# A change to a kernel

A Trainium2 kernel in Tile. Each change is traced through the code before it is run; then its result is given, and at the end why.

## The inputs

The reference program's inputs, by name, type and shape:

~~~text
x: float32 [2, 256, 512]
ctx_4096: float32 [2, 512, 512]
mask_1x1xSxS2_ff0: float32 [1, 1, 256, 512]
L0_xattn_x1_scale: float32 [1]
L0_xattn_x1_zp: float32 [1]
L0_xattn_x2_scale: float32 [1]
L0_xattn_x2_zp: float32 [1]
L0_ffn_router_w: float32 [512, 16]
L0_ffn_router_b: float32 [16]
L0_ffn_router_bias: float32 [16]
L0_ffn_ew1: float32 [16, 512, 128]
L0_ffn_eb1: float32 [16, 128]
L0_ffn_ew2: float32 [16, 512, 128]
L0_ffn_eb2: float32 [16, 128]
L0_ffn_ew3: float32 [16, 128, 512]
L0_ffn_eb3: float32 [16, 512]
L0_ffn_sw1: float32 [512, 256]
L0_ffn_sb1: float32 [256]
L0_ffn_sw2: float32 [512, 256]
L0_ffn_sb2: float32 [256]
L0_ffn_sw3: float32 [256, 512]
L0_ffn_sb3: float32 [512]
L1_xattn_q_proj_w: float32 [4096, 512]
L1_xattn_k_proj_w: float32 [1024, 512]
L1_xattn_v_proj_w: float32 [1024, 512]
L1_xattn_o_proj_w: float32 [512, 4096]
L1_xattn_q_norm_w: float32 [128]
L1_xattn_k_norm_w: float32 [128]
L1_ffn_A_w: float32 [512, 512]
L1_ffn_B_w: float32 [512, 512]
L1_ffn_Wq_w: float32 [16, 512]
L1_ffn_keys: float32 [64, 16]
~~~

## The kernel

This version passes the check below.

~~~python
from contextlib import ExitStack
import concourse.bass as bass
import concourse.tile as tile
from concourse import mybir
from concourse.masks import make_identity
from concourse._compat import with_exitstack
FP = mybir.dt.float32
BF = mybir.dt.bfloat16
I32 = mybir.dt.int32
AF = mybir.ActivationFunctionType
ALU = mybir.AluOpType
AX = mybir.AxisListType
P = 128
D = 512
KC = D // P
B, S, S2 = 2, 256, 512
NQ = P // 32
T = B * S
NT = T // P
M = B * S2 // P
NE, G, GE = 16, 4, 4
NX = NE + 2
NKV, REP, HD = 8, 4, 128
NL = 64
RANK = D // NL
RD = 16
LN_EPS = 1e-5
RMS_EPS = 1e-5
MAGIC = 12582912.0
BIG = 3.0e38
C_B1, C_B2, C_QN, C_KN = 0, NX, 2 * NX, 2 * NX + 1
@with_exitstack
def tile_fq_moe_xattn_lora(
    ctx: ExitStack,
    tc: tile.TileContext,
    x: bass.AP,
    cx: bass.AP,
    cxT: bass.AP,
    mask: bass.AP,
    fq: bass.AP,
    rw: bass.AP,
    rb: bass.AP,
    cols: bass.AP,
    wexp: bass.AP,
    b3: bass.AP,
    wkv: bass.AP,
    wqo: bass.AP,
    wab: bass.AP,
    wr: bass.AP,
    keysT: bass.AP,
    out: bass.AP,
):
    nc = tc.nc
    const = ctx.enter_context(tc.tile_pool(name="const", bufs=1))
    keep = ctx.enter_context(tc.tile_pool(name="keep", bufs=1))
    wring = ctx.enter_context(tc.tile_pool(name="wring", bufs=4))
    small = ctx.enter_context(tc.tile_pool(name="small", bufs=4))
    xwork = ctx.enter_context(tc.tile_pool(name="xwork", bufs=2))
    psa = ctx.enter_context(tc.tile_pool(name="psa", bufs=4, space=bass.MemoryType.PSUM))
    psb = ctx.enter_context(tc.tile_pool(name="psb", bufs=4, space=bass.MemoryType.PSUM))
    def bank_a(name):
        return psa.tile([P, 512], FP, tag="a", name=name)
    def bank_b(name):
        return psb.tile([P, 512], FP, tag="b", name=name)
    def weights(src, name):
        n = src.shape[1]
        t = wring.tile([P, 4, 512], FP, tag="w", name=name)
        nc.sync.dma_start(t[:, :n, :], src)
        return t
    ident = const.tile([P, P], FP, name="ident")
    make_identity(nc, ident)
    identb = const.tile([P, P], BF, name="identb")
    nc.gpsimd.tensor_copy(identb, ident)
    nhalf = const.tile([P, REP], FP, name="nhalf")
    nc.gpsimd.memset(nhalf, -0.5)
    fqs = const.tile([P, 4], FP, name="fqs")
    nc.scalar.dma_start(fqs, fq.partition_broadcast(P))
    onesb = const.tile([P, P], BF, name="onesb")
    nc.gpsimd.memset(onesb, 1.0)
    enum = const.tile([P, NE], FP, name="enum")
    nc.gpsimd.iota(
        enum, pattern=[[1, NE]], base=0, channel_multiplier=0, allow_small_or_imprecise_dtypes=True
    )
    pidx = const.tile([P, 1], FP, name="pidx")
    nc.gpsimd.iota(
        pidx, pattern=[[1, 1]], base=0, channel_multiplier=1, allow_small_or_imprecise_dtypes=True
    )
    sb3 = const.tile([P, D], FP, name="sb3")
    nc.gpsimd.dma_start(sb3, b3[NE : NE + 1, :].rearrange("a d -> (a d)").partition_broadcast(P))
    colv = const.tile([P, 2 * NX + 2], FP, name="colv")
    nc.gpsimd.dma_start(colv, cols)
    qkn = const.tile([P, 1], FP, name="qkn")
    nc.gpsimd.tensor_tensor(
        qkn, colv[:, C_QN : C_QN + 1], colv[:, C_KN : C_KN + 1], ALU.mult
    )
    moe = ctx.enter_context(ExitStack())
    rtp = moe.enter_context(tc.tile_pool(name="rtp", bufs=1))
    mwork = moe.enter_context(tc.tile_pool(name="mwork", bufs=3))
    wpick = moe.enter_context(tc.tile_pool(name="wpick", bufs=2))
    early = moe.enter_context(ExitStack())
    cbig = early.enter_context(tc.tile_pool(name="cbig", bufs=1))
    ework = early.enter_context(tc.tile_pool(name="ework", bufs=2))
    cwork = early.enter_context(tc.tile_pool(name="cwork", bufs=3))
    qwork = early.enter_context(tc.tile_pool(name="qwork", bufs=4))
    cT = cbig.tile([P, B, KC, S2], FP, tag="cT", name="cT")
    wk0 = wring.tile([P, KC, 512], FP, tag="w", name="wk0")
    xs = []
    for kc in range(KC):
        nc.sync.dma_start(cT[:, 0, kc, :], cxT[:, 0, kc, :])
        nc.scalar.dma_start(wk0[:, kc, :], wkv[0][:, kc, :])
        t = kc
        xt = keep.tile([P, D], FP, tag=f"x{t}", name=f"x{t}")
        nc.sync.dma_start(xt, x[t * P : (t + 1) * P, :])
        xs.append(xt)
    nc.sync.dma_start(cT[:, 1], cxT[:, 1])
    cts = []
    for m in range(M):
        ct = cwork.tile([P, D], FP, tag="ct", name=f"ct{m}")
        nc.sync.dma_start(ct, cx[m * P : (m + 1) * P, :])
        cts.append(ct)
    xnT = keep.tile([P, KC, T], FP, tag="xnT", name="xnT")
    kT = keep.tile([P, NQ, B, 2, KC, 4, 32], FP, tag="kT", name="kT")
    vv = keep.tile([P, M, NKV * HD], FP, tag="vv", name="vv")
    maskt = keep.tile([P, S // P, S2], FP, tag="mask", name="maskt")
    rfq = const.tile([P, 4], FP, name="rfq")
    nc.vector.reciprocal(rfq, fqs)
    def inv_sqrt(dst, src):
        n = src.shape[1]
        nc.gpsimd.tensor_tensor(dst, src, nhalf[:, :n], ALU.pow)
    def layernorm(dst, src):
        st = small.tile([P, nc.vector.BN_STATS_DIM], FP, tag="st", name="st")
        nc.vector.bn_stats(st, src)
        mv = small.tile([P, nc.vector.BN_AGGR_DIM], FP, tag="mv", name="mv")
        nc.vector.bn_aggr(mv, st)
        ve = small.tile([P, 1], FP, tag="ve", name="ve")
        nc.vector.tensor_scalar_add(ve, mv[:, 1:2], LN_EPS)
        rs = small.tile([P, 1], FP, tag="rs", name="rs")
        inv_sqrt(rs, ve)
        nc.vector.tensor_scalar(dst, src, mv[:, 0:1], rs, ALU.subtract, ALU.mult)
    def quantised(dst, src):
        nc.vector.tensor_scalar(src, src, 0.0, 255.0, ALU.max, ALU.min)
        nc.vector.tensor_scalar(dst, src, MAGIC, MAGIC + 128.0, ALU.add, ALU.subtract)
    def transposed(dst, src, name):
        pt = bank_b(name)
        n = dst.shape[1]
        for c in range(n):
            nc.tensor.transpose(pt[:, c * P : (c + 1) * P], src[:, c * P : (c + 1) * P], ident)
        nc.scalar.copy(dst, pt[:, : n * P].rearrange("p (c q) -> p c q", q=P))
    def context_product(c, w, m, name, bank=None):
        st = m % (S2 // P)
        ps = (bank or bank_a)(name)
        for kc in range(KC):
            nc.tensor.matmul(
                ps, lhsT=c[:, kc, st * P : (st + 1) * P], rhs=w[:, kc, :],
                start=(kc == 0), stop=(kc == KC - 1),
            )
        return ps
    def blocks_turned(z, src):
        nc.vector.transpose(z, src)
    def moved(engines, dst, z):
        for r in range(NQ):
            for a in range(NQ):
                w = (a + r) % NQ
                engines[a % len(engines)].dma_start(
                    dst[w * 32 : (w + 1) * 32, a], z[a * 32 : (a + 1) * 32, w]
                )
    xn_of = {}
    def normed(li, t):
        xn_of[t] = xwork.tile([P, D], FP, tag="xn", name=f"xn{li}_{t}")
        layernorm(xn_of[t], xs[t])
    def turned(li, t):
        transposed(xnT[:, :, t * P : (t + 1) * P], xn_of.pop(t), f"pxn{li}_{t}")
    def normed_and_transposed(li):
        for t in range(NT):
            normed(li, t)
            turned(li, t)
    fqd = const.tile([P, 8], FP, name="fqd")
    dd1, dd2, s12, s12d1, s12d2, call = (fqd[:, j : j + 1] for j in range(6))
    z_of = fqs.rearrange("p (k two) -> p k two", two=2)[:, :, 1]
    nc.gpsimd.tensor_scalar(fqd[:, 0:2], z_of, -1.0, 128.0, ALU.mult, ALU.add)
    nc.gpsimd.tensor_tensor(s12, fqs[:, 0:1], fqs[:, 2:3], ALU.mult)
    nc.gpsimd.tensor_scalar(fqd[:, 3:5], fqd[:, 0:2], s12, None, ALU.mult)
    nc.gpsimd.tensor_scalar(call, dd1, s12d2, float(D), ALU.mult, ALU.mult)
    zk = [
        vv[:, b * KC : (b + 1) * KC, 512:].rearrange("p w (m h j) -> p w m h j", m=KC, h=4)
        for b in range(B)
    ]
    def key_norm(hf, m, pk):
        sq = ework.tile([P, 4, HD], FP, tag="sq", name=f"ksq{hf}_{m}")
        nc.scalar.activation(sq, pk.rearrange("p (h d) -> p h d", d=HD), AF.Square)
        ss = small.tile([P, 4], FP, tag="kss", name=f"kss{hf}_{m}")
        nc.vector.tensor_reduce(ss, sq, AX.X, ALU.add)
        nc.vector.tensor_scalar(ss, ss, 1.0 / HD, RMS_EPS, ALU.mult, ALU.add)
        rk = small.tile([P, 4], FP, tag="krs", name=f"krs{hf}_{m}")
        inv_sqrt(rk, ss)
        kn = ework.tile([P, 4, HD], FP, tag="kn", name=f"kn{hf}_{m}")
        nc.vector.tensor_tensor(
            kn, pk.rearrange("p (h d) -> p h d", d=HD),
            rk.unsqueeze(2).to_broadcast([P, 4, HD]), ALU.mult,
        )
        b, mb = divmod(m, KC)
        blocks_turned(zk[b][:, :, mb].rearrange("p w h j -> p h w j"), kn.rearrange("p h d -> p (h d)"))
        if mb == KC - 1:
            dst = kT[:, :, b, hf].rearrange("p a m h j -> p a (m h j)")
            moved([nc.sync], dst, zk[b].rearrange("p w m h j -> p w (m h j)"))
            nc.scalar.mul(dst, dst, qkn)
    first = [bank_a(f"pk0_{m}") for m in range(M // B)]
    for kc in range(KC):
        for m, pk in enumerate(first):
            nc.tensor.matmul(
                pk, lhsT=cT[:, 0, kc, m * P : (m + 1) * P], rhs=wk0[:, kc, :],
                start=(kc == 0), stop=(kc == KC - 1),
            )
    q1T = cbig.tile([P, KC, T], BF, tag="q1T", name="q1T")
    rowq = const.tile([P, NT], FP, name="rowq")
    q1s = []
    for t in range(NT):
        xn = xwork.tile([P, D], FP, tag="xn", name=f"xn0_{t}")
        layernorm(xn, xs[t])
        nc.vector.tensor_scalar(xn, xn, rfq[:, 0:1], fqs[:, 1:2], ALU.mult, ALU.add)
        q1 = qwork.tile([P, D], BF, tag="q1", name=f"q1_{t}")
        quantised(q1, xn)
        junk = xwork.tile([P, D], BF, tag="junk", name=f"qjunk{t}", bufs=1)
        nc.scalar.activation(junk, q1, AF.Copy, accum_out=rowq[:, t : t + 1])
        q1s.append(q1)
    second = [context_product(cT[:, 1], wk0, m, f"pk0_{m}", bank_b) for m in (4, 5)]
    for m, pk in enumerate(first):
        key_norm(0, m, pk)
    for tt in range(NT // 2):
        pt = psb.tile([P, 2, D], BF, tag="b", name=f"pxq{tt}")
        for k in range(2):
            for c in range(KC):
                nc.tensor.transpose(
                    pt[:, k, c * P : (c + 1) * P], q1s[2 * tt + k][:, c * P : (c + 1) * P], identb
                )
        nc.scalar.copy(
            q1T[:, :, 2 * tt * P : (2 * tt + 2) * P].rearrange("p c (k q) -> p k c q", k=2),
            pt.rearrange("p k (c q) -> p k c q", q=P),
        )
    for m, pk in zip((4, 5), second):
        key_norm(0, m, pk)
    cq = cbig.tile([P, M, D], BF, tag="cq", name="cq")
    shift = const.tile([P, 1], FP, name="shift")
    nc.gpsimd.memset(shift, -(MAGIC + 128.0))
    rowc = const.tile([P, NT], FP, name="rowc")
    nc.vector.tensor_scalar(rowc, rowq, s12d2, call, ALU.mult, ALU.add)
    for b in range(B):
        for m in range(b * KC, (b + 1) * KC):
            ct = cts[m]
            nc.scalar.activation(ct, ct, AF.Relu, scale=rfq[:, 2:3], bias=fqs[:, 3:4])
            nc.vector.tensor_scalar(ct, ct, 255.0, MAGIC, ALU.min, ALU.add)
            nc.scalar.activation(cq[:, m, :], ct, AF.Identity, bias=shift)
        m = 6 + b
        key_norm(0, m, context_product(cT[:, 1], wk0, m, f"pk0_{m}"))
        pcol = bank_b(f"pcol{b}")
        for kc in range(KC):
            nc.tensor.matmul(
                pcol, lhsT=onesb, rhs=cq[:, b * KC + kc, :],
                start=(kc == 0), stop=(kc == KC - 1),
            )
        colc = xwork.tile([P, D], FP, tag="xn", name=f"colc{b}")
        nc.scalar.mul(colc, pcol, s12d1)
        for t in range(b * NT // B, (b + 1) * NT // B):
            nc.vector.scalar_tensor_tensor(
                xs[t], xs[t], rowc[:, t : t + 1], colc, ALU.add, ALU.add
            )
            po = bank_b(f"pfq{t}")
            for kc in range(KC):
                nc.tensor.matmul(
                    po, lhsT=q1T[:, kc, t * P : (t + 1) * P], rhs=cq[:, b * KC + kc, :],
                    start=(kc == 0), stop=(kc == KC - 1),
                )
            nc.vector.scalar_tensor_tensor(xs[t], po, s12, xs[t], ALU.mult, ALU.add)
    rws = const.tile([P, KC, NE], FP, name="rws")
    nc.sync.dma_start(rws, rw)
    rbs = const.tile([P, 2 * NE], FP, name="rbs")
    nc.sync.dma_start(rbs, rb.partition_broadcast(P))
    nc.sync.dma_start(maskt, mask.rearrange("(a p) s -> p a s", p=P))
    wrs = const.tile([P, KC, RD], FP, name="wrs")
    nc.sync.dma_start(wrs, wr)
    keyss = const.tile([RD, NL], FP, name="keyss")
    nc.sync.dma_start(keyss, keysT)
    before = rtp.tile([P, NE, NE], FP, name="before")
    nc.gpsimd.memset(before, 1.0)
    nc.gpsimd.affine_select(
        out=before, in_=before, compare_op=ALU.is_ge, fill=0.0,
        base=-1, pattern=[[1, NE], [-1, NE]], channel_multiplier=0,
    )
    normed_and_transposed(1)
    sc = rtp.tile([P, NT, NE], FP, name="sc")
    for t in range(NT):
        pl = bank_b(f"plog{t}")
        for kc in range(KC):
            nc.tensor.matmul(
                pl[:, :NE], lhsT=xnT[:, kc, t * P : (t + 1) * P], rhs=rws[:, kc, :],
                start=(kc == 0), stop=(kc == KC - 1),
            )
        lg = small.tile([P, NE], FP, tag="lg", name=f"lg{t}")
        nc.vector.tensor_add(lg, pl[:, :NE], rbs[:, :NE])
        nm = small.tile([P, 1], FP, tag="lnm", name=f"lnm{t}")
        nc.vector.tensor_reduce(nm, lg, AX.X, ALU.max, negate=True)
        sm = small.tile([P, 1], FP, tag="lsm", name=f"lsm{t}")
        nc.scalar.activation(lg, lg, AF.Exp, bias=nm, accum_out=sm)
        rs = small.tile([P, 1], FP, tag="lrs", name=f"lrs{t}")
        nc.vector.reciprocal(rs, sm)
        nc.vector.scalar_tensor_tensor(sc[:, t, :], lg, rs, rbs[:, NE:], ALU.mult, ALU.add)
    def ranks(vals, n, name):
        k = vals.shape[1]
        other = vals.unsqueeze(2).to_broadcast([P, k, n, n])
        own = vals.unsqueeze(3).to_broadcast([P, k, n, n])
        gt = rtp.tile([P, k, n, n], FP, tag="gt", name=f"gt{name}")
        eq = rtp.tile([P, k, n, n], FP, tag="eq", name=f"eq{name}")
        nc.vector.tensor_tensor(gt, other, own, ALU.is_gt)
        nc.vector.tensor_tensor(eq, other, own, ALU.is_equal)
        nc.vector.tensor_tensor(
            eq, eq, before[:, :n, :n].unsqueeze(1).to_broadcast([P, k, n, n]), ALU.mult
        )
        nc.vector.tensor_add(gt, gt, eq)
        rk = rtp.tile([P, k, n], FP, name=f"rank{name}")
        nc.vector.tensor_reduce(rk, gt, AX.X, ALU.add)
        return rk
    sc_g = sc.rearrange("p t (g k) -> p (t g) k", k=GE)
    gm = rtp.tile([P, NT, G], FP, name="gm")
    nc.vector.tensor_reduce(gm.rearrange("p t g -> p (t g)"), sc_g, AX.X, ALU.max)
    grank = ranks(gm, G, "g").rearrange("p t g -> p (t g)")
    gkeep = rtp.tile([P, NT * G], FP, name="gkeep")
    nc.vector.tensor_scalar(gkeep, grank, 2.0, None, ALU.is_lt)
    goff = rtp.tile([P, NT * G], FP, name="goff")
    nc.vector.tensor_scalar(goff, gkeep, BIG, BIG, ALU.mult, ALU.subtract)
    mk = rtp.tile([P, NT, NE], FP, name="mk")
    mk_g = mk.rearrange("p t (g k) -> p (t g) k", k=GE)
    nc.vector.tensor_tensor(
        mk_g, sc_g, gkeep.unsqueeze(2).to_broadcast([P, NT * G, GE]), ALU.mult
    )
    nc.vector.tensor_tensor(
        mk_g, mk_g, goff.unsqueeze(2).to_broadcast([P, NT * G, GE]), ALU.add
    )
    erank = ranks(mk, NE, "e")
    gate = rtp.tile([P, NT, NE], FP, name="gate")
    nc.vector.scalar_tensor_tensor(gate, erank, 2.0, sc, ALU.is_lt, ALU.mult)
    sel = rtp.tile([P, NT, NE], BF, name="sel")
    nc.vector.tensor_scalar(sel, erank, 2.0, None, ALU.is_lt)
    pcnt = bank_b("pcnt")
    nc.tensor.matmul(
        pcnt[:, : NT * NE], lhsT=onesb, rhs=sel.rearrange("p t e -> p (t e)"),
        start=True, stop=True,
    )
    cnt = rtp.tile([P, NE], FP, name="cnt")
    nc.vector.tensor_reduce(
        cnt, pcnt[:, : NT * NE].rearrange("p (t e) -> p e t", e=NE), AX.X, ALU.add
    )
    act = rtp.tile([P, 1, NE], FP, name="act")
    nc.vector.tensor_scalar(act[:, 0, :], cnt, 0.5, None, ALU.is_gt)
    arank = ranks(act, NE, "a")
    nactf = rtp.tile([P, 1], FP, name="nactf")
    nc.vector.tensor_reduce(nactf, act[:, 0, :], AX.X, ALU.add)
    nacti = rtp.tile([P, 1], I32, name="nacti")
    nc.vector.tensor_copy(nacti, nactf)
    def picked(pool, r, name):
        def looked_up(table, tag):
            junk = pool.tile([P, NE], FP, tag="junk", name=f"junk{tag}{name}")
            o = pool.tile([P, 1], FP, tag=tag, name=f"{tag}{name}")
            nc.vector.scalar_tensor_tensor(
                junk, arank[:, 0, :], r, table, ALU.is_equal, ALU.mult, accum_out=o
            )
            return o
        ef = looked_up(enum, "ef")
        ri = pool.tile([P, 2], I32, tag="ri", name=f"ri{name}")
        nc.vector.tensor_scalar(ri[:, 0:1], ef, float(P), pidx, ALU.mult, ALU.add)
        nc.vector.tensor_copy(ri[:, 1:2], ef)
        w = pool.tile([P, 3 * D], FP, tag="wd", name=f"wd{name}")
        nc.gpsimd.indirect_dma_start(
            out=w, out_offset=None, in_=wexp.rearrange("e p j d -> (e p) (j d)"),
            in_offset=bass.IndirectOffsetOnAxis(ap=ri[:, 0:1], axis=0),
        )
        bb = pool.tile([P, D], FP, tag="bb", name=f"bb{name}")
        nc.gpsimd.indirect_dma_start(
            out=bb, out_offset=None, in_=b3,
            in_offset=bass.IndirectOffsetOnAxis(ap=ri[:, 1:2], axis=0),
        )
        b1 = looked_up(colv[:, C_B1 : C_B1 + NE], "b1")
        b2 = looked_up(colv[:, C_B2 : C_B2 + NE], "b2")
        gs = [looked_up(gate[:, t, :], f"g{t}") for t in range(NT)]
        return w.rearrange("p (j d) -> p j d", d=D), bb, b1, b2, gs
    static = [picked(wpick, float(r), f"r{r}") for r in range(2)]
    for t in range(NT):
        nc.vector.tensor_add(xs[t], xs[t], sb3)
        for r in range(2):
            nc.vector.scalar_tensor_tensor(
                xs[t], static[r][1], static[r][4][t], xs[t], ALU.mult, ALU.add
            )
    w = weights(wkv[1], "wk1")
    for m in range(M):
        key_norm(1, m, context_product(cT[:, m * P // S2], w, m, f"pk1_{m}"))
    w = weights(wkv[2], "wv0")
    for m in range(M):
        pv = context_product(cT[:, m * P // S2], w, m, f"pv0_{m}")
        nc.scalar.copy(vv[:, m, :512], pv)
    early.close()
    def hidden(w, b1, b2, name):
        hs = []
        for j in range(2):
            ph = bank_b(f"ph{name}_{j}")
            for kc in range(KC):
                nc.tensor.matmul(
                    ph, lhsT=w[:, j, kc * P : (kc + 1) * P], rhs=xnT[:, kc, :],
                    start=(kc == 0), stop=(kc == KC - 1),
                )
            hs.append(ph)
        a = xwork.tile([P, T], FP, tag="xn", name=f"a{name}")
        nc.scalar.activation(a, hs[0], AF.Silu, bias=b1)
        h = mwork.tile([P, T], FP, tag="h", name=f"h{name}")
        nc.vector.scalar_tensor_tensor(h, hs[1], b2, a, ALU.add, ALU.mult)
        return h
    def put_out(ys, h, w3, start, stop):
        for t in range(NT):
            nc.tensor.matmul(
                ys[t], lhsT=h[:, t * P : (t + 1) * P], rhs=w3, start=start, stop=stop
            )
    def add_gated(ys, gs):
        for t in range(NT):
            nc.vector.scalar_tensor_tensor(xs[t], ys[t], gs[t], xs[t], ALU.mult, ALU.add)
    shared = []
    for j in range(2):
        e = NE + j
        w = weights(wexp[e], f"we{e}")
        shared.append((
            hidden(w, colv[:, C_B1 + e : C_B1 + e + 1], colv[:, C_B2 + e : C_B2 + e + 1], f"s{j}"),
            w,
        ))
    h0 = hidden(static[0][0], static[0][2], static[0][3], "r0")
    ys = [bank_a(f"ysh{t}") for t in range(NT)]
    for j, (h, w) in enumerate(shared):
        put_out(ys, h, w[:, 2, :], j == 0, j == 1)
    for t in range(NT):
        nc.vector.tensor_add(xs[t], xs[t], ys[t])
    h1 = hidden(static[1][0], static[1][2], static[1][3], "r1")
    for r, h in enumerate((h0, h1)):
        ys = [bank_a(f"yr{r}_{t}") for t in range(NT)]
        put_out(ys, h, static[r][0][:, 2, :], True, True)
        add_gated(ys, static[r][4])
    wv1 = weights(wkv[3], "wv1")
    cT1 = [weights(cxT[:, b], f"cT1_{b}") for b in range(B)]
    wqs, wos = {0: weights(wqo[0, 0], "wq0")}, {}
    nact = nc.values_load(nacti[0:1, 0:1], min_val=2, max_val=NE)
    with tc.If(nact > 2):
        with ExitStack() as more:
            mpool = more.enter_context(tc.tile_pool(name="mpool", bufs=1))
            cur = mpool.tile([P, 1], FP, name="cur")
            nc.vector.memset(cur, 1.0)
            with tc.For_i(2, nact, 1):
                nc.vector.tensor_scalar_add(cur, cur, 1.0)
                w, bb, b1, b2, gs = picked(mpool, cur, "m")
                for t in range(NT):
                    nc.vector.scalar_tensor_tensor(xs[t], bb, gs[t], xs[t], ALU.mult, ALU.add)
                h = hidden(w, b1, b2, "m")
                ys = [bank_a(f"ym{t}") for t in range(NT)]
                put_out(ys, h, w[:, 2, :], True, True)
                add_gated(ys, gs)
    moe.close()
    with ExitStack() as att:
        qpool = att.enter_context(tc.tile_pool(name="qpool", bufs=2))
        zqp = att.enter_context(tc.tile_pool(name="zqp", bufs=1))
        qtp = att.enter_context(tc.tile_pool(name="qtp", bufs=3))
        opool = att.enter_context(tc.tile_pool(name="opool", bufs=2))
        spool = att.enter_context(tc.tile_pool(name="spool", bufs=6))
        zpool = att.enter_context(tc.tile_pool(name="zpool", bufs=2))
        ptp = att.enter_context(tc.tile_pool(name="ptp", bufs=2))
        astat = att.enter_context(tc.tile_pool(name="astat", bufs=10))
        fwork = att.enter_context(tc.tile_pool(name="fwork", bufs=2))
        units = [(g, t) for g in range(NKV) for t in range(NT)]
        def values(ms):
            for m in ms:
                pv = context_product(cT1[m * P // S2], wv1, m, f"pv1_{m}")
                nc.scalar.copy(vv[:, m, 512:], pv)
        def normed_queries(g, t):
            pq = bank_b(f"pq{g}_{t}")
            for kc in range(KC):
                nc.tensor.matmul(
                    pq, lhsT=xnT[:, kc, t * P : (t + 1) * P], rhs=wqs[g][:, kc, :],
                    start=(kc == 0), stop=(kc == KC - 1),
                )
            pqh = pq.rearrange("p (h d) -> p h d", d=HD)
            qn = qpool.tile([P, REP, HD], FP, tag="qn", name=f"qn{g}_{t}")
            ss = small.tile([P, REP], FP, tag="qss", name=f"qss{g}_{t}")
            nc.scalar.activation(qn, pqh, AF.Square)
            nc.vector.tensor_reduce(ss, qn, AX.X, ALU.add)
            nc.vector.tensor_scalar_add(ss, ss, HD * RMS_EPS)
            rq = small.tile([P, REP], FP, tag="qrs", name=f"qrs{g}_{t}")
            inv_sqrt(rq, ss)
            nc.vector.tensor_tensor(
                qn, pqh, rq.unsqueeze(2).to_broadcast([P, REP, HD]), ALU.mult
            )
            if t % 2 == 0:
                zq_of[g, t // 2] = zqp.tile(
                    [P, NQ, 32, 2, REP], FP, tag="zq", name=f"zq{g}_{t // 2}"
                )
            blocks_turned(
                zq_of[g, t // 2][:, :, :, t % 2].rearrange("p w j h -> p h w j"),
                qn.rearrange("p h d -> p (h d)"),
            )
            if t % 2 == 1:
                qT = qtp.tile([P, NQ, 32, 2, REP], FP, tag="qT", name=f"qT{g}_{t // 2}")
                moved(
                    [nc.gpsimd, nc.sync] if (g, t) in ((0, 1), (NKV - 1, 3)) else [nc.gpsimd],
                    qT.rearrange("p a j t h -> p a (j t h)"),
                    zq_of.pop((g, t // 2)).rearrange("p w j t h -> p w (j t h)"),
                )
                qT_of[g, t // 2] = qT.rearrange("p a j t h -> p (a j) t h")
        def probs(g, t, qT):
            b, mt = divmod(t, S // P)
            z = zpool.tile([P, NQ, S2 // P, REP, 32], FP, tag="z", name=f"z{g}_{t}")
            for h in range(REP):
                sps = bank_a(f"ps{g}_{t}_{h}")
                nc.tensor.matmul(
                    sps, lhsT=qT[:, :, t % 2, h],
                    rhs=kT[:, :, b, g // 4, :, g % 4, :].rearrange("p a m j -> p m a j"),
                    start=True, stop=True,
                )
                s = spool.tile([P, S2], FP, tag="s", name=f"s{g}_{t}_{h}")
                nm = astat.tile([P, 1], FP, tag="nm", name=f"nm{g}_{t}_{h}")
                nc.vector.tensor_tensor_reduce(
                    out=s, in0=sps, in1=maskt[:, mt, :], scale=-1.0, scalar=BIG,
                    op0=ALU.add, op1=ALU.min, accum_out=nm,
                )
                sm = astat.tile([P, 1], FP, tag="sm", name=f"sm{g}_{t}_{h}")
                nc.scalar.activation(s, s, AF.Exp, bias=nm, scale=-1.0, accum_out=sm)
                rs = astat.tile([P, 1], FP, tag="rs", name=f"rs{g}_{t}_{h}")
                nc.vector.reciprocal(rs, sm)
                nc.vector.tensor_scalar_mul(s, s, rs)
                blocks_turned(z[:, :, :, h, :].rearrange("p w c j -> p c w j"), s)
            pT = ptp.tile([P, NQ, S2 // P, REP, 32], FP, tag="pT", name=f"pT{g}_{t}")
            moved(
                [nc.sync], pT.rearrange("p a c h j -> p a (c h j)"),
                z.rearrange("p w c h j -> p w (c h j)"),
            )
            return pT
        def attend(g, t, pT):
            b = t // (S // P)
            po = bank_b(f"pav{g}_{t}")
            for c in range(S2 // P):
                nc.tensor.matmul(
                    po, lhsT=vv[:, b * (S2 // P) + c, g * HD : (g + 1) * HD],
                    rhs=pT[:, :, c, :, :],
                    start=(c == 0), stop=(c == S2 // P - 1),
                )
            oT = opool.tile([P, REP, NQ, 32], FP, tag="oT", name=f"oT{g}_{t}")
            nc.scalar.copy(
                oT.rearrange("p h a j -> p a h j"),
                po.rearrange("p (a h j) -> p a h j", a=NQ, h=REP),
            )
            return oT
        def project(g, t, oT):
            px = bank_b(f"px{g}_{t}")
            for h in range(REP):
                nc.tensor.matmul(
                    px, lhsT=oT[:, h].rearrange("p a j -> p (a j)"), rhs=wos[g][:, h, :],
                    start=(h == 0), stop=(h == REP - 1),
                )
            nc.vector.tensor_add(xs[t], xs[t], px)
        wab_of, f_of = [], {}
        def gates_in(t):
            rows = slice(t * P, (t + 1) * P)
            turned(3, t)
            pq = bank_b(f"pqr{t}")
            for kc in range(KC):
                nc.tensor.matmul(
                    pq[:RD, :P], lhsT=wrs[:, kc, :], rhs=xnT[:, kc, rows],
                    start=(kc == 0), stop=(kc == KC - 1),
                )
            qr = fwork.tile([RD, P], FP, tag="qr", name=f"qr{t}")
            nc.scalar.copy(qr, pq[:RD, :P])
            psc = bank_b(f"psc{t}")
            nc.tensor.matmul(psc[:, :NL], lhsT=qr, rhs=keyss, start=True, stop=True)
            pz = bank_a(f"pz{t}")
            for kc in range(KC):
                nc.tensor.matmul(
                    pz, lhsT=xnT[:, kc, rows], rhs=wab_of[0][:, kc, :],
                    start=(kc == 0), stop=(kc == KC - 1),
                )
            s = fwork.tile([P, NL], FP, tag="fs", name=f"fs{t}")
            nc.vector.tensor_copy(s, psc[:, :NL])
            top = fwork.tile([P, 8], FP, tag="top", name=f"top{t}")
            nc.vector.max(out=top, in_=s)
            r1 = fwork.tile([P, NL], FP, tag="r1", name=f"r1_{t}")
            nc.vector.match_replace(out=r1, in_to_replace=top, in_values=s, imm_value=-BIG)
            nxt = fwork.tile([P, 8], FP, tag="nxt", name=f"nxt{t}")
            nc.vector.max(out=nxt, in_=r1)
            r2 = fwork.tile([P, NL], FP, tag="r2", name=f"r2_{t}")
            nc.vector.match_replace(out=r2, in_to_replace=nxt, in_values=r1, imm_value=-BIG)
            nm = fwork.tile([P, 1], FP, tag="fnm", name=f"fnm{t}")
            nc.vector.tensor_scalar_mul(nm, top[:, 0:1], -1.0)
            ex = fwork.tile([P, NL], FP, tag="ex", name=f"ex{t}")
            nc.scalar.activation(ex, s, AF.Exp, bias=nm)
            ga = fwork.tile([P, NL], FP, tag="ga", name=f"ga{t}")
            nc.vector.scalar_tensor_tensor(ga, r2, -BIG, ex, ALU.is_le, ALU.mult)
            sm = fwork.tile([P, 1], FP, tag="fsm", name=f"fsm{t}")
            nc.vector.tensor_reduce(sm, ga, AX.X, ALU.add)
            rs = fwork.tile([P, 1], FP, tag="frs", name=f"frs{t}")
            nc.vector.reciprocal(rs, sm)
            nc.vector.tensor_scalar(ga, ga, rs, 2.0, ALU.mult, ALU.mult)
            zg = qpool.tile([P, NL, RANK], FP, tag="qn", name=f"zg{t}")
            nc.vector.tensor_tensor(
                zg, pz.rearrange("p (e r) -> p e r", r=RANK),
                ga.unsqueeze(2).to_broadcast([P, NL, RANK]), ALU.mult,
            )
            f_of[t] = zg
        def ranked_out(t):
            zT = opool.tile([P, KC, P], FP, tag="oT", name=f"zT{t}")
            transposed(zT, f_of.pop(t).rearrange("p e r -> p (e r)"), f"pzT{t}")
            po = bank_a(f"pout{t}")
            for kc in range(KC):
                nc.tensor.matmul(
                    po, lhsT=zT[:, kc, :], rhs=wab_of[1][:, kc, :],
                    start=(kc == 0), stop=(kc == KC - 1),
                )
            ot = spool.tile([P, D], FP, tag="s", name=f"ot{t}")
            nc.vector.tensor_add(ot, xs[t], po)
            nc.sync.dma_start(out[t * P : (t + 1) * P, :], ot)
        zq_of, qT_of, pT_of = {}, {}, {}
        n = len(units)
        def next_queries(u):
            g, t = units[u]
            if t == 0:
                wos[g] = weights(wqo[g, 1], f"wo{g}")
            if t == 1 and g + 1 < NKV:
                wqs[g + 1] = weights(wqo[g + 1, 0], f"wq{g + 1}")
            normed_queries(g, t)
        def next_probs(u):
            g, t = units[u]
            pT_of[u] = probs(g, t, qT_of[g, t // 2])
        values((0,))
        normed_and_transposed(2)
        next_queries(0)
        next_queries(1)
        values((1, 2, 3))
        next_queries(2)
        next_queries(3)
        next_probs(0)
        values((4,))
        next_probs(1)
        values((5,))
        next_queries(4)
        values((6, 7))
        for i in range(n - NT):
            if i + 5 < n:
                next_probs(i + 2)
                oT = attend(*units[i], pT_of.pop(i))
                next_queries(i + 5)
            else:
                wab_of.extend(weights(wab[k], f"wab{k}") for k in range(2))
                oT = attend(*units[i], pT_of.pop(i))
                next_probs(i + 2)
            project(*units[i], oT)
        i, g = n - NT, NKV - 1
        oT = attend(g, 0, pT_of.pop(i))
        next_probs(i + 2)
        project(g, 0, oT)
        normed(3, 0)
        oT = attend(g, 1, pT_of.pop(i + 1))
        next_probs(i + 3)
        project(g, 1, oT)
        normed(3, 1)
        gates_in(0)
        oT = attend(g, 2, pT_of.pop(i + 2))
        gates_in(1)
        project(g, 2, oT)
        normed(3, 2)
        ranked_out(0)
        oT = attend(g, 3, pT_of.pop(i + 3))
        ranked_out(1)
        project(g, 3, oT)
        normed(3, 3)
        gates_in(2)
        gates_in(3)
        ranked_out(2)
        ranked_out(3)
_INS = ["x", "cx", "cxT", "mask", "fq", "rw", "rb", "cols", "wexp", "b3", "wkv", "wqo", "wab", "wr", "keysT"]
def _layout(i):
    import numpy as np
    a = {k: np.asarray(v) for k, v in i.items()}
    f0, at, f1 = "L0_ffn_", "L1_xattn_", "L1_ffn_"
    def chunked(w):
        return w.reshape(KC, P, -1).transpose(1, 0, 2)
    exp = []
    for e in range(NE):
        exp.append((a[f0 + "ew1"][e], a[f0 + "ew2"][e], a[f0 + "ew3"][e]))
    for j in range(2):
        c = slice(j * P, (j + 1) * P)
        exp.append((a[f0 + "sw1"][:, c], a[f0 + "sw2"][:, c], a[f0 + "sw3"][c]))
    wexp = np.stack(
        [np.stack([chunked(u).reshape(P, D), chunked(v).reshape(P, D), w], axis=1) for u, v, w in exp]
    )
    cols = np.concatenate(
        [
            a[f0 + "eb1"].T, a[f0 + "sb1"].reshape(2, P).T,
            a[f0 + "eb2"].T, a[f0 + "sb2"].reshape(2, P).T,
            a[at + "q_norm_w"][:, None], a[at + "k_norm_w"][:, None],
        ],
        axis=1,
    )
    wk, wv = chunked(a[at + "k_proj_w"].T), chunked(a[at + "v_proj_w"].T)
    wkv = np.stack([wk[:, :, :512], wk[:, :, 512:], wv[:, :, :512], wv[:, :, 512:]])
    wq = chunked(a[at + "q_proj_w"].T)
    wo = a[at + "o_proj_w"].T.reshape(NKV, REP, HD, D).transpose(0, 2, 1, 3)
    wqo = np.stack(
        [np.stack([wq[:, :, g * 512 : (g + 1) * 512], wo[g]]) for g in range(NKV)]
    )
    cx = a["ctx_4096"]
    n = "L0_xattn_"
    laid = {
        "x": a["x"].reshape(T, D),
        "cx": cx.reshape(B * S2, D),
        "cxT": cx.transpose(2, 0, 1).reshape(KC, P, B, S2).transpose(1, 2, 0, 3),
        "mask": a["mask_1x1xSxS2_ff0"].reshape(S, S2),
        "fq": np.concatenate([a[n + "x1_scale"], a[n + "x1_zp"], a[n + "x2_scale"], a[n + "x2_zp"]]),
        "rw": chunked(a[f0 + "router_w"]),
        "rb": np.concatenate([a[f0 + "router_b"], a[f0 + "router_bias"]]),
        "cols": cols,
        "wexp": wexp,
        "b3": np.concatenate([a[f0 + "eb3"], a[f0 + "sb3"][None]]),
        "wkv": wkv,
        "wqo": wqo,
        "wab": np.stack([chunked(a[f1 + "A_w"].T), chunked(a[f1 + "B_w"].T)]),
        "wr": chunked(a[f1 + "Wq_w"].T),
        "keysT": a[f1 + "keys"].T,
    }
    return {k: np.ascontiguousarray(v) for k, v in laid.items()}
def kernel(**inputs):
    import concourse.bacc as _bacc
    from concourse.bass_utils import run_bass_kernel_spmd as _run
    nc = _bacc.Bacc("TRN2", target_bir_lowering=False, num_devices=1)
    laid = _layout(inputs)
    arrays, args = {}, []
    for name in _INS:
        v = laid[name]
        arrays[f"in_{name}_dram"] = v
        args.append(
            nc.dram_tensor(f"in_{name}_dram", v.shape, mybir.dt.from_np(v.dtype), kind="ExternalInput").ap()
        )
    args.append(nc.dram_tensor("out_0_dram", (T, D), FP, kind="ExternalOutput").ap())
    with tile.TileContext(nc) as tc:
        tile_fq_moe_xattn_lora(tc, *args)
    r = _run(nc, [arrays], core_ids=[0])
    return r.results[0]["out_0_dram"].reshape(B, S, D)
~~~

## The check

Each version is built for the chip and then run in the instruction-level simulator with its race detector on. The run must end, and the outputs must be finite and agree with the reference within bounds. A version can fail by a data race, a semaphore race, a deadlock, NaN or inf, wrong values, a read of memory that it has not written, or a refusal by the build. The simulator fills memory that was never written with NaN and refuses most reads of bytes that still belong to an earlier tile. Tile gives a tile its slot at its first write; tiles of one tag take their slots in the order in which the code first writes them, while other ready work may be reordered; a deadlock over slots is found when the kernel is built.

## Change 1, to the kernel above

~~~diff
--- before.py
+++ after.py
@@ -57,11 +57,14 @@
     small = ctx.enter_context(tc.tile_pool(name="small", bufs=4))
     xwork = ctx.enter_context(tc.tile_pool(name="xwork", bufs=2))
     psa = ctx.enter_context(tc.tile_pool(name="psa", bufs=4, space=bass.MemoryType.PSUM))
-    psb = ctx.enter_context(tc.tile_pool(name="psb", bufs=4, space=bass.MemoryType.PSUM))
+    psb = ctx.enter_context(tc.tile_pool(name="psb", bufs=2, space=bass.MemoryType.PSUM))
+    psq = ctx.enter_context(tc.tile_pool(name="psq", bufs=2, space=bass.MemoryType.PSUM))
+    turns = [psb, psq]
     def bank_a(name):
         return psa.tile([P, 512], FP, tag="a", name=name)
     def bank_b(name):
-        return psb.tile([P, 512], FP, tag="b", name=name)
+        turns.append(turns.pop(0))
+        return turns[-1].tile([P, 512], FP, tag="b", name=name)
     def weights(src, name):
         n = src.shape[1]
         t = wring.tile([P, 4, 512], FP, tag="w", name=name)
@@ -227,7 +230,8 @@
     for m, pk in enumerate(first):
         key_norm(0, m, pk)
     for tt in range(NT // 2):
-        pt = psb.tile([P, 2, D], BF, tag="b", name=f"pxq{tt}")
+        pt = turns[0].tile([P, 2, D], BF, tag="b", name=f"pxq{tt}")
+        turns.append(turns.pop(0))
         for k in range(2):
             for c in range(KC):
                 nc.tensor.transpose(
@@ -467,38 +471,40 @@
         zpool = att.enter_context(tc.tile_pool(name="zpool", bufs=2))
         ptp = att.enter_context(tc.tile_pool(name="ptp", bufs=2))
         astat = att.enter_context(tc.tile_pool(name="astat", bufs=10))
+        wsump = att.enter_context(tc.tile_pool(name="wsump", bufs=2))
+        usum = att.enter_context(tc.tile_pool(name="usum", bufs=1))
         fwork = att.enter_context(tc.tile_pool(name="fwork", bufs=2))
         units = [(g, t) for g in range(NKV) for t in range(NT)]
         def values(ms):
             for m in ms:
                 pv = context_product(cT1[m * P // S2], wv1, m, f"pv1_{m}")
                 nc.scalar.copy(vv[:, m, 512:], pv)
-        def normed_queries(g, t):
-            pq = bank_b(f"pq{g}_{t}")
-            for kc in range(KC):
-                nc.tensor.matmul(
-                    pq, lhsT=xnT[:, kc, t * P : (t + 1) * P], rhs=wqs[g][:, kc, :],
-                    start=(kc == 0), stop=(kc == KC - 1),
-                )
-            pqh = pq.rearrange("p (h d) -> p h d", d=HD)
-            qn = qpool.tile([P, REP, HD], FP, tag="qn", name=f"qn{g}_{t}")
-            ss = small.tile([P, REP], FP, tag="qss", name=f"qss{g}_{t}")
-            nc.scalar.activation(qn, pqh, AF.Square)
-            nc.vector.tensor_reduce(ss, qn, AX.X, ALU.add)
-            nc.vector.tensor_scalar_add(ss, ss, HD * RMS_EPS)
-            rq = small.tile([P, REP], FP, tag="qrs", name=f"qrs{g}_{t}")
-            inv_sqrt(rq, ss)
-            nc.vector.tensor_tensor(
-                qn, pqh, rq.unsqueeze(2).to_broadcast([P, REP, HD]), ALU.mult
-            )
-            if t % 2 == 0:
-                zq_of[g, t // 2] = zqp.tile(
-                    [P, NQ, 32, 2, REP], FP, tag="zq", name=f"zq{g}_{t // 2}"
-                )
-            blocks_turned(
-                zq_of[g, t // 2][:, :, :, t % 2].rearrange("p w j h -> p h w j"),
-                qn.rearrange("p h d -> p (h d)"),
-            )
+        def normed_queries(g, tiles, pqs):
+            qns, rqs = [], []
+            for t, pq in zip(tiles, pqs):
+                qn = qpool.tile([P, REP, HD], FP, tag="qn", name=f"qn{g}_{t}")
+                nc.scalar.activation(qn, pq.rearrange("p (h d) -> p h d", d=HD), AF.Square)
+                qns.append(qn)
+            for t, qn in zip(tiles, qns):
+                ss = small.tile([P, REP], FP, tag="qss", name=f"qss{g}_{t}")
+                nc.vector.tensor_reduce(ss, qn, AX.X, ALU.add)
+                nc.vector.tensor_scalar_add(ss, ss, HD * RMS_EPS)
+                rq = small.tile([P, REP], FP, tag="qrs", name=f"qrs{g}_{t}")
+                inv_sqrt(rq, ss)
+                rqs.append(rq)
+            for t, pq, qn, rq in zip(tiles, pqs, qns, rqs):
+                nc.vector.tensor_tensor(
+                    qn, pq.rearrange("p (h d) -> p h d", d=HD),
+                    rq.unsqueeze(2).to_broadcast([P, REP, HD]), ALU.mult,
+                )
+                if t % 2 == 0:
+                    zq_of[g, t // 2] = zqp.tile(
+                        [P, NQ, 32, 2, REP], FP, tag="zq", name=f"zq{g}_{t // 2}"
+                    )
+                blocks_turned(
+                    zq_of[g, t // 2][:, :, :, t % 2].rearrange("p w j h -> p h w j"),
+                    qn.rearrange("p h d -> p (h d)"),
+                )
             if t % 2 == 1:
                 qT = qtp.tile([P, NQ, 32, 2, REP], FP, tag="qT", name=f"qT{g}_{t // 2}")
                 moved(
@@ -507,6 +513,71 @@
                     zq_of.pop((g, t // 2)).rearrange("p w j t h -> p w (j t h)"),
                 )
                 qT_of[g, t // 2] = qT.rearrange("p a j t h -> p (a j) t h")
+        xsum = wsump.tile([P, 4, 2, B, P], FP, tag="xsum", name="xsum", bufs=1)
+        def token_sums():
+            a = xnT.rearrange("p (i k) (b o q) -> p i k b o q", i=2, b=B, o=2)
+            a11, a12 = a[:, 0, :, :, 0], a[:, 1, :, :, 0]
+            a21, a22 = a[:, 0, :, :, 1], a[:, 1, :, :, 1]
+            s1, s2, s3, s4 = (xsum[:, j] for j in range(4))
+            nc.vector.tensor_tensor(s1, a21, a22, ALU.add)
+            nc.vector.tensor_tensor(s2, s1, a11, ALU.subtract)
+            nc.vector.tensor_tensor(s3, a11, a21, ALU.subtract)
+            nc.vector.tensor_tensor(s4, a12, s2, ALU.subtract)
+        def weight_sums(g):
+            w = wqs[g].rearrange("p (i k) (j n) -> p i j k n", i=2, j=2)
+            b11, b12, b21, b22 = w[:, 0, 0], w[:, 0, 1], w[:, 1, 0], w[:, 1, 1]
+            ws = wsump.tile([P, 3, 2, 256], FP, tag="wsum", name=f"wsum{g}")
+            t2, t3, t4 = (ws[:, j] for j in range(3))
+            nc.gpsimd.tensor_tensor(t3, b22, b12, ALU.subtract)
+            nc.gpsimd.tensor_tensor(b12, b12, b11, ALU.subtract)
+            nc.gpsimd.tensor_tensor(t2, b22, b12, ALU.subtract)
+            nc.gpsimd.tensor_tensor(t4, b21, t2, ALU.subtract)
+            wsum_of[g] = (b11, b21, b22, b12, t2, t3, t4)
+        def block_product(dst, xblock, wblock, first):
+            for k in range(2):
+                nc.tensor.matmul(
+                    dst, lhsT=xblock[:, k], rhs=wblock[:, k],
+                    start=first and k == 0, stop=k == 1,
+                    skip_group_check=True,
+                )
+        def queries_begun(g, b):
+            a = xnT.rearrange("p (i k) (b o q) -> p i b o k q", i=2, b=B, o=2)
+            b11, b21, b22, t1, t2, t3, t4 = wsum_of[g]
+            pe, po = (
+                psq.tile([P, 2, 256], FP, tag="b", name=f"pq{g}_{2 * b + o}") for o in range(2)
+            )
+            block_product(pe[:, 0], a[:, 0, b, 0], b11, True)
+            block_product(po[:, 1], xsum[:, 1, :, b], t2, True)
+            block_product(po[:, 0], xsum[:, 2, :, b], t3, True)
+            block_product(pe[:, 1], xsum[:, 0, :, b], t1, True)
+            m1 = usum.tile([P, 256], FP, tag="m1", name=f"m1_{g}_{b}")
+            nc.scalar.copy(m1, pe[:, 0])
+            u2 = usum.tile([P, 256], FP, tag="u2", name=f"u2_{g}_{b}")
+            nc.vector.tensor_tensor(u2, m1, po[:, 1], ALU.add)
+            u3 = usum.tile([P, 256], FP, tag="u3", name=f"u3_{g}_{b}")
+            nc.vector.tensor_tensor(u3, u2, po[:, 0], ALU.add)
+            nc.vector.tensor_tensor(po[:, 1], u3, pe[:, 1], ALU.add)
+            begun[g, b] = pe, po, u2
+        def queries_ended(g, b):
+            a = xnT.rearrange("p (i k) (b o q) -> p i b o k q", i=2, b=B, o=2)
+            b11, b21, b22, t1, t2, t3, t4 = wsum_of[g]
+            pe, po, u2 = begun.pop((g, b))
+            block_product(pe[:, 0], a[:, 1, b, 0], b21, False)
+            block_product(po[:, 0], a[:, 1, b, 1], t4, False)
+            block_product(pe[:, 1], xsum[:, 3, :, b], b22, False)
+            nc.vector.tensor_tensor(po[:, 0], u2, po[:, 0], ALU.add)
+            nc.vector.tensor_tensor(pe[:, 1], u2, pe[:, 1], ALU.add)
+            normed_queries(
+                g, (2 * b, 2 * b + 1), [q.rearrange("p j n -> p (j n)") for q in (pe, po)]
+            )
+        def plain_queries(g, t):
+            pq = psq.tile([P, 512], FP, tag="b", name=f"pq{g}_{t}")
+            for kc in range(KC):
+                nc.tensor.matmul(
+                    pq, lhsT=xnT[:, kc, t * P : (t + 1) * P], rhs=wqs[g][:, kc, :],
+                    start=(kc == 0), stop=(kc == KC - 1),
+                )
+            normed_queries(g, (t,), (pq,))
         def probs(g, t, qT):
             b, mt = divmod(t, S // P)
             z = zpool.tile([P, NQ, S2 // P, REP, 32], FP, tag="z", name=f"z{g}_{t}")
@@ -531,7 +602,8 @@
                 blocks_turned(z[:, :, :, h, :].rearrange("p w c j -> p c w j"), s)
             pT = ptp.tile([P, NQ, S2 // P, REP, 32], FP, tag="pT", name=f"pT{g}_{t}")
             moved(
-                [nc.sync], pT.rearrange("p a c h j -> p a (c h j)"),
+                [nc.sync, nc.gpsimd] if g == NKV - 1 else [nc.sync],
+                pT.rearrange("p a c h j -> p a (c h j)"),
                 z.rearrange("p w c h j -> p w (c h j)"),
             )
             return pT
@@ -617,18 +689,26 @@
             ot = spool.tile([P, D], FP, tag="s", name=f"ot{t}")
             nc.vector.tensor_add(ot, xs[t], po)
             nc.sync.dma_start(out[t * P : (t + 1) * P, :], ot)
-        zq_of, qT_of, pT_of = {}, {}, {}
+        zq_of, qT_of, pT_of, wsum_of, begun = {}, {}, {}, {}, {}
         n = len(units)
         def next_queries(u):
             g, t = units[u]
-            if t == 0:
+            if g == 0:
+                plain_queries(g, t)
+            elif t % 2 == 0:
+                queries_begun(g, t // 2)
+            else:
+                queries_ended(g, t // 2)
+            if t == 0 and g + 1 < NKV:
+                wqs[g + 1] = weights(wqo[g + 1, 0], f"wq{g + 1}")
+            if t == 2:
                 wos[g] = weights(wqo[g, 1], f"wo{g}")
-            if t == 1 and g + 1 < NKV:
-                wqs[g + 1] = weights(wqo[g + 1, 0], f"wq{g + 1}")
-            normed_queries(g, t)
+                if g + 1 < NKV:
+                    weight_sums(g + 1)
         def next_probs(u):
             g, t = units[u]
             pT_of[u] = probs(g, t, qT_of[g, t // 2])
+        turns.pop(turns.index(psq))
         values((0,))
         normed_and_transposed(2)
         next_queries(0)
@@ -637,6 +717,7 @@
         next_queries(2)
         next_queries(3)
         next_probs(0)
+        token_sums()
         values((4,))
         next_probs(1)
         values((5,))
@@ -652,6 +733,7 @@
                 oT = attend(*units[i], pT_of.pop(i))
                 next_probs(i + 2)
             project(*units[i], oT)
+        turns.append(psq)
         i, g = n - NT, NKV - 1
         oT = attend(g, 0, pT_of.pop(i))
         next_probs(i + 2)
~~~

### Trace

1. The diff, hunk by hunk.
- PSUM pools: `psb` goes from 4 to 2 buffers, `psq` with 2 is added, and `bank_b` alternates through `turns`.
- `pxq` takes `turns[0]` and rotates the list.
- Attention pools: `wsump` (bufs=2) and `usum` (bufs=1) are added beside the existing ones.
- `normed_queries` now takes lists of tiles and PSUM operands.
- `token_sums`, `weight_sums`, `block_product`, `queries_begun`, `queries_ended` and `plain_queries` are new. Their tags are `xsum`, `wsum`, `m1`, `u2`, `u3` and psq's `b`.
- `probs` moves over two queues in the last group.
- `next_queries` loads `wq{g+1}` at t=0 and `wo{g}` at t=2. `turns.pop` and `turns.append(psq)` bracket the main loop, and `token_sums()` is placed after `next_probs(0)`.

2. PSUM count: psa 4 + psb 2 + psq 2 = 8 banks, which is all of them. `turns.append(turns.pop(0))` followed by `turns[-1]` uses the former head, and `pxq` uses the head and then rotates, so the order remains psb, psq, psb, psq. The two held tiles in `second` take one bank of each pool, and `pxq0` and `pxq1` take the others. That closes for the early part.

3. Does psq block in the main loop? After the pop, `turns` is `[psb]`, so only queries use psq. `queries_begun(1, 0)` takes both banks at unit 4, and `queries_ended(1, 0)` at unit 5 frees them through `normed_queries`. The last pair is units 30 and 31; unit 31 is issued at i = 26, and psq rejoins after the loop. No third holder appears between begin and end.

4. Weight ring of 4: wv1, cT1_0, cT1_1 and wq0 are live. wq1 comes first and can take cT1_0's slot after `values((1, 2, 3))`. wo0 can take wq0's slot after unit 3, and wq2 a slot freed by `values((6, 7))`. Later wq3 can take wq1's slot after unit 7. No weight needed to release a slot waits on itself.

5. Algebra. `a11, a12` are first-row blocks by contraction half, and `a21, a22` are the second row.
- s1 = a21+a22, s2 = s1−a11, s3 = a11−a21, s4 = a12−s2.
- t3 = b22−b12 is read before b12 becomes t1 = b12−b11. Then t2 = b22−t1, and t4 = b21−t2 is the negated usual term, matching its addition.
- The wanted sums are C11 = a11·b11 + a12·b21, C12 = u2+s1·t1+s4·b22, C21 = u3+a22·t4 and C22 = u3+s1·t1.
These identities hold. `wsum` has two buffers, and wsum3 is written at unit 10, after wsum1's last use at unit 7.

6. Operand legality: `weight_sums` runs on GpSimd with SBUF operands only. Each Vector add in `queries_begun` has one PSUM input beside an SBUF one (`m1`, `po[:, 1]`; `u3`, `pe[:, 1]`), so the limit of one PSUM tensor input holds. `xsum` is written in full by four Vector instructions before `xsum[:, 1, :, b]` is read.

7. Does C11 survive the start flags? `pe` is [P, 2, 256] fp32, 2048 bytes, exactly one bank. `block_product(pe[:, 0], a[:, 0, b, 0], b11, True)` leaves a11·b11 in half 0. Then `block_product(pe[:, 1], xsum[:, 0, :, b], t1, True)` starts again in that bank. The Trainium skill's PSUM page states that a first matmul clears the written-bits of the whole 2 KiB bank over its quadrants, leaving data alone.

8. In `queries_ended`, `block_product(pe[:, 0], a[:, 1, b, 0], b21, False)` therefore finds clear bits. At k=0 it overwrites a11·b11, and at k=1 it adds. C11 becomes a12·b21 alone. Nothing restores `m1` there; it went only into u2. This hits columns 0..255 of every even tile in groups 1 to 7. For `po`, half 0 is started last, so its later product accumulates properly; half 1 is finished by Vector. Thus any build that runs carries finite wrong queries.

9. Does the SBUF space hold? Persistent pools, bytes per partition:
- keep: x 8192 + xnT 8192 + kT 32768 + vv 32768 + mask 4096 = 86016.
- wring 4 × 8192 = 32768.
- const about 4480, small about 1664, xwork 4096 + 1024 = 5120.
Sum: 130048.

10. Attention pools, all open together:
- qpool 4096, zqp 4096, qtp 12288, opool 4096, spool 12288.
- zpool 2 × 8192 = 16384, ptp 16384, astat 960, fwork about 3904.
These make 74496, so the old total is 204544. New: `xsum` 4·2·2·128·4 = 8192, `wsum` 2 × 3·2·256·4 = 12288, `usum` 3 × 1024 = 3072; together 23552. The new total is 228096 bytes, or 222.75 KiB.

11. The Trainium skill's SBUF page gives 224 KiB active and about 208 KiB usable (212992 bytes) after the DMA-descriptor scratch. The kernel uses GpSimd DMAs, which need that scratch. The excess is 15104 bytes, far above padding uncertainty.

12. Cross-check against the old kernel's early peak:
- rtp 10880, mwork 6144, wpick 17024.
- cbig 28672, ework 8192, cwork 6144, qwork 4096.
These add 81152 to 130048, giving 211200, which fits about 212,800 with about 1,600 spare. The count is therefore consistent with the constants of the passing code. `moe.close()` precedes the attention pools, so its space is already counted as returned; `keep`, `wring` and `const` remain open.

13. The other places: `moved` with two queues writes disjoint blocks, and Tile orders their consumers. The changed `normed_queries` uses the last `t`, which is odd for a pair, so `qT` is made once per pair.

14. Two faults stand. The space overflow of about 15 KiB would be met while building, before any value exists. The cleared bits in `pe` give finite wrong queries should a build nevertheless allocate the pools. The build refusal is the forecast, with wrong values as the alternative if the scratch is not set aside.

Verdict before the run: the build refuses it (chance of passing: 3 in 100).

### Result

The version was refused by the build.

~~~text
ValueError: Not enough space for pool "wsump" with 20 kb per partition, max_allocated=0 in MemoryType.SB. There was 11.90625 kb per partition left
  Pool allocated at kernel.py:474
  line 825, in kernel: tile_fq_moe_xattn_lora(tc, *args)
~~~

## Trying a fix

Steps 9 to 11 found the space fault: `wsump` asks 20 kb of 11.90625 kb, and `usum` (3 kb) and `fwork` (about 3.8 kb) follow. Buffers must shrink by about 15 kb. Steps 7 and 8 found the second fault: the later start in `pe` must go.

~~~diff
--- before.py
+++ after.py
@@ -468,9 +468,9 @@
         qtp = att.enter_context(tc.tile_pool(name="qtp", bufs=3))
         opool = att.enter_context(tc.tile_pool(name="opool", bufs=2))
-        spool = att.enter_context(tc.tile_pool(name="spool", bufs=6))
-        zpool = att.enter_context(tc.tile_pool(name="zpool", bufs=2))
+        spool = att.enter_context(tc.tile_pool(name="spool", bufs=5))
+        zpool = att.enter_context(tc.tile_pool(name="zpool", bufs=1))
         ptp = att.enter_context(tc.tile_pool(name="ptp", bufs=2))
         astat = att.enter_context(tc.tile_pool(name="astat", bufs=10))
-        wsump = att.enter_context(tc.tile_pool(name="wsump", bufs=2))
+        wsump = att.enter_context(tc.tile_pool(name="wsump", bufs=1))
         usum = att.enter_context(tc.tile_pool(name="usum", bufs=1))
         fwork = att.enter_context(tc.tile_pool(name="fwork", bufs=2))
@@ -550,5 +550,5 @@
             block_product(po[:, 1], xsum[:, 1, :, b], t2, True)
             block_product(po[:, 0], xsum[:, 2, :, b], t3, True)
-            block_product(pe[:, 1], xsum[:, 0, :, b], t1, True)
+            block_product(pe[:, 1], xsum[:, 0, :, b], t1, False)
             m1 = usum.tile([P, 256], FP, tag="m1", name=f"m1_{g}_{b}")
             nc.scalar.copy(m1, pe[:, 0])
@@ -704,6 +704,6 @@
             if t == 2:
                 wos[g] = weights(wqo[g, 1], f"wo{g}")
-                if g + 1 < NKV:
-                    weight_sums(g + 1)
+            if t == 3 and g + 1 < NKV:
+                weight_sums(g + 1)
         def next_probs(u):
             g, t = units[u]
~~~

`zpool` and `spool` return 8 and 2 kb, leaving 21.90625 kb; `wsump` now takes 14, `usum` 3 and `fwork` about 3.8, so about 1 kb remains. Single `wsum` and `z` slots add waits; `weight_sums` now follows the old sums' last reader, and each `z` waits only on earlier moves. Without its second start, `pe` half 1 overwrites on cleared bits and half 0 keeps its product. The unrun slot order is the main risk. Chance of passing: 86 in 100.

The patched version passed the check.

The run confirms that the pools fit and the outputs agree; the patched version was not run on a chip. The patch cures both faults, though no hunk was tested alone. It gives up the second `z` slot, one `spool` buffer and the second `wsum` buffer. Two "must"s are false: dead tiles such as `sb3`, last read before the attention pools open, could have given part of the space, and adding `m1` later could replace the lost product. No explicit edge orders the halves of `pe` or `po`.

## Why change 1 failed

The deciding rule is the per-partition budget of SBUF: all pools open together have to fit. Before the change the attention pools fitted with 8288 bytes to spare.

The second rule is the one the trace takes from the Trainium skill's PSUM page: no further start in a bank and quadrant while a matmul is still to continue a partial sum there. Before the change each query tile filled its bank and was started once, at `kc == 0`.

On a chip. The build refuses this version, so no program exists and nothing reaches a chip.

The trace in hindsight. Steps 9 to 11 decided it, and their cause is the real one. Their pool sums leave 12352 bytes where the message leaves 12192, so 160 bytes are unaccounted for and the excess of step 11, "15104 bytes", is 15264.

Steps 7 and 8 hold by the code and the PSUM page. The refusal hid their fault, and no run tested the second start in `pe` alone. Step 8's "accumulates properly" for `po` rests on half 0 being started after half 1. The patched version passed with that order kept as traced: Tile gives two TensorE accesses to one bank of a tile queue order, and no more than that.

To carry over. When a change adds SBUF pools, tags or buffers, multiply each tag's largest tile by its buffer count and add all pools open at once, scratch included, before tracing values.
